# A change to a kernel

A Trainium2 kernel in raw Bass. Each change is traced through the code before it is run; then its result is given, and at the end why.

## The inputs

The reference program's inputs, by name, type and shape:

~~~text
x: float32 [8, 64, 512]
ctx_1024: float32 [8, 512, 512]
L0_xattn_Wg: float32 [512, 512]
L0_xattn_bg: float32 [512]
L0_xattn_Wo: float32 [512, 512]
L0_xattn_bo: float32 [512]
L0_attn_Wq: float32 [512, 512]
L0_attn_Wk: float32 [512, 512]
L0_attn_Wv: float32 [512, 512]
L0_attn_Wb: float32 [4, 512]
L0_attn_conv_q: float32 [512, 4]
L0_attn_conv_k: float32 [512, 4]
L0_attn_conv_v: float32 [512, 4]
L0_attn_fir_s: float32 [4, 128, 3]
L0_attn_fir_m: float32 [4, 128, 15]
L0_attn_fir_l: float32 [4, 128, 63]
L0_attn_gate_w: float32 [4, 5, 512]
L0_attn_gate_b: float32 [4, 5]
L0_attn_log_temp: float32 [4, 1]
L0_attn_eps_param: float32 [4, 1]
L0_attn_norm_w: float32 [128]
L0_attn_Wo: float32 [512, 512]
L0_ffn_gate_w: float32 [8, 512]
L0_ffn_gate_bias: float32 [8]
L0_ffn_w1: float32 [8, 512, 512]
L0_ffn_w3: float32 [8, 512, 512]
L0_ffn_w2: float32 [8, 512, 512]
L0_ffn_sw1: float32 [1024, 512]
L0_ffn_sw3: float32 [1024, 512]
L0_ffn_sw2: float32 [512, 1024]
~~~

## The kernel

This version passes the check below. Parts that the changes do not touch are left out, as marked.

~~~python
from contextlib import ExitStack
import numpy as np
import concourse.bass as bass
from concourse import mybir
P = 128
B, L, D = 8, 64, 512
TK = 512
H, DV = 4, 128
NT = B * L // P
PAIR = P // L
DC = D // P
NTOK = B * L
KS, KM, KL, KC = 3, 15, 63, 4
NE, NSH, FF = 8, 2, 512
# ... lines 15 to 18 left out
LEVELS = (2, 4, 8, 16, 32)
NPROB = 5
# ... lines 21 to 28 stand in the diff
R_GB = R_BO + D
R_TEMP = R_GB + H * NPROB
R_EPS = R_TEMP + H
R_RB = R_EPS + H
NROW = R_RB + NE
M_ID, M_STRICT, M_INCL, M_L1 = 0, 1, 2, 3
M_BEFORE = M_L1 + 1 + len(LEVELS)
NMASK = M_BEFORE + 1
TOPK = 2
NBLK = NTOK * TOPK // P + NE - 1
GB = 4
# ... lines 40 to 47 left out
ALU = mybir.AluOpType
ACT = mybir.ActivationFunctionType
# ... lines 50 to 56 stand in the diff
        def sem(name):
            return stack.enter_context(nc.semaphore(name))
        x = sb("x", [P, NT, D])
        xnT = sb("xnT", [P, DC, NTOK])
        early = sb("early", [P, 3, 2048])
        cols = sb("cols", [P, NCOL])
        rows = sb("rows", [P, NROW])
# ... lines 64 to 69 stand in the diff
            part = sb("part", [P, 3, 4, 512], held=before)
        xe = sb("xe", [P, 2, 2, DC, 512], F32R)
        wsp = sb("wsp", [P, 4, 2, 2048], F32R)
        xnr = sb("xnr", [P, 2, NT, D], F32R)
        hTs = sb("hTs", [P, 2, 2, 512], F32R)
        planes = sb("planes", [P, TOPK, NTOK])
        back = sb("back", [P, 2, NTOK], F32R)
# ... lines 77 to 81 left out
        masks = consts[:, 0:NMASK * P].rearrange("p (m n) -> p m n", n=P)
        bank = [stack.enter_context(nc.psum_tensor(f"bank{i}", [P, 512], F32)) for i in range(8)]
        ident = masks[:, M_ID, :]
        ctxT = [ring[:, t, 0:4096].rearrange("p (b c k) -> p b c k", b=PAIR, c=DC) for t in range(NT)]
        ctx = [ring[:, t, 4096:8192].rearrange("p (b c d) -> p b c d", b=PAIR, c=TK // P) for t in range(NT)]
        wgT, wox, xn = part[:, 0], part[:, 1], part[:, 2]
        yT = early[:, 0, :].rearrange("p (c n) -> p c n", c=DC)
# ... lines 89 to 94 stand in the diff
        vP, kP, qP, kbP = (ring[:, 1, 2048 * i:2048 * i + 2048].rearrange("p (h n) -> p h n", h=H) for i in range(4))
        plane = [vP, kP, qP]
# ... lines 97 to 104 stand in the diff
            at[0] += n
            assert at[0] <= 1330
            return small[:, at[0] - n:at[0]]
        stats = take(NT * 6).rearrange("p (t n) -> p t n", t=NT)
        mv = take(NT * 2).rearrange("p (t n) -> p t n", t=NT)
        rs_in, rs_y, rs_a, rs_b = take(32), take(32), take(32), take(32)
        half = take(32)
        ones = take(2)
        mx, mc, nb, c0s, sm, rsm = (take(NT) for _ in range(6))
        lg = take(NT * 24).rearrange("p (t n) -> p t n", t=NT)
        gt = take(NT * 20).rearrange("p (t n) -> p t n", t=NT)
        gtm = take(NT * H)
        beta = take(NT * H).rearrange("p (t h) -> p t h", t=NT)
        itemp, epsc, epsm = take(H), take(H), take(H)
        ktr = take(32)
        cc = take(NT * 24).rearrange("p (t n) -> p t n", t=NT)
        orr = take(H * NT)
# ... lines 122 to 136 left out
        rq = take(NT)
        ld_x = [sem(f"ld_x{t}") for t in range(NT)]
        ld_masks, ld_cols, ld_rows, ld_wg, ld_wox, ld_wqkv, ld_wod = (
# ... lines 140 to 151 stand in the diff
                 "mt_ready", "at_done", "at_ready", "tt1_ready", "t1_done", "t1_ready", "lt_ready", "yl_done",
                 "yl_ready", "z_done", "zt_done", "t_upd", "tt_upd", "u_done", "u_ready", "o_done", "d_ready",
                 "bc_done", "weighted", "o_ready", "osq_ready", "osum_done", "m_done", "x2_done", "rout_done",
                 "rout_read", "rexp_wanted", "rexp_done", "h1_done", "h3_done", "fsilu_done", "wod_scaled",
# ... lines 156 to 162 stand in the diff
            for_count[s.name] = for_count.get(s.name, 0) + 1
            ins.then_inc(s, 1)
            return for_count[s.name]
        def after(eng, ins, s):
            eng.wait_ge(s, signal(ins, s))
        PIECES = [("shared", w, e) for e in range(NSH) for w in range(3)]
# ... lines 169 to 195 left out
        def _(sp):
            sp.dma_start(x[:, 0], x_in[0]).then_inc(ld_x[0], 16)
            sp.dma_start(consts[:], masks_in).then_inc(ld_masks, 16)
            for t in range(1, NT):
                sp.dma_start(x[:, t], x_in[t]).then_inc(ld_x[t], 16)
# ... lines 201 to 206 stand in the diff
                if t == 0:
                    sp.dma_start(wox, wox_in).then_inc(ld_wox, 16)
            sp.wait_ge(S["oT_done"], 1)
            sp.dma_start(ring[:, 0, 0:6144], wqkv_in).then_inc(ld_wqkv, 16)
            sp.dma_start(ring[:, 0, 6144:8192], wod_in).then_inc(ld_wod, 16)
            sp.wait_ge(S["sumsq_done"], 2 * H)
            sp.wait_ge(S["proj_done"], NT)
            for i, (kind, which, n) in enumerate(PIECES):
                if i >= 3:
                    sp.wait_ge(S["w_hi"], i - 2)
                    sp.wait_ge(S["w_lo"], i - 2)
                if kind == "shared":
                    src = wffn_in[NE + n, :, 2048 * which:2048 * (which + 1)]
                else:
                    if i == 2 * NSH + NSH:
                        sp.wait_ge(S["expert_ready"], 1)
                    src = wffn_in[bass.ds(expert_of(sp, n), 1), :, 2048 * which:2048 * (which + 1)]
                    src = src.rearrange("o p n -> (o p) n")
                sp.dma_start(early[:, i % 3, :], src).then_inc(ld_raw[i % 3], 16)
                if i == 3:
                    sp.wait_ge(S["xr_lo"], 2 * NT)
                    sp.dma_start(iota[:], iota_in).then_inc(ld_iota, 16)
            for t in range(NT):
                sp.wait_ge(S["acc_done"], t + 1)
                sp.dma_start(out[t], x[:, t]).then_inc(stored, 16)
            sp.wait_ge(stored, 16 * NT)
        @block.gpsimd
        def _(pool):
# ... lines 235 to 247 stand in the diff
                        pool.wait_ge(S["mt_ready"], h + 1)
                    else:
                        pool.wait_ge(S["yl_done"], H * (l - 1) + h + 1)
                    m = masks[:, M_L1 + 1 + l, :].unsqueeze(1).broadcast_to([P, NT, P])
                    pool.tensor_tensor(lt[:, h].rearrange("p (t n) -> p t n", t=NT),
                                       mt[:, h].rearrange("p (t n) -> p t n", t=NT), m,
                                       ALU.mult).then_inc(S["lt_ready"], 1)
            for h in range(H):
                pool.wait_ge(S["weighted"], NPROB * (h + 1))
                after(pool, pool.tensor_tensor(branch[0][:, h], branch[0][:, h], branch[1][:, h], ALU.add), pool_step)
# ... lines 258 to 266 stand in the diff
                pe.wait_ge(S["xn_ready"], layer * NT + t + 1)
                if layer == 0 and t == 0:
                    pe.wait_ge(ld_masks, 16)
                if t >= 2:
                    pe.wait_ge(S["xnT_ready"], layer * NT + t - 1)
# ... lines 272 to 278 left out
            for t in range(NT):
                pe.wait_ge(S["xnT_ready"], t + 1)
                if t >= 2:
                    pe.wait_ge(S["yT_ready"], t - 1)
                for c in range(DC):
                    for e in range(DC):
# ... lines 285 to 295 stand in the diff
                if t >= 2:
                    pe.wait_ge(S["exp_done"], t - 1)
                for c in range(DC):
                    for b in range(PAIR):
                        last = pe.matmul(bank[5 + t % 2][b * L:(b + 1) * L, :],
                                         yT[:, c, t * P + b * L:t * P + (b + 1) * L], ctxT[t][:, b, c, :],
# ... lines 302 to 308 stand in the diff
                    last = pe.transpose(bank[7][:, k * P:(k + 1) * P], probs_b[:, t % 2, k * P:(k + 1) * P], ident)
                last.then_inc(S["pT_done"], 1)
                pe.wait_ge(S["pT_ready"], t + 1)
                pe.wait_ge(ld_ctx[t], 16)
# ... lines 313 to 326 stand in the diff
                pe.wait_ge(ld_wox, 16)
                if t < 2:
                    pe.wait_ge(S["yT_ready"], NT)
                else:
                    pe.wait_ge(S["x1_done"], t - 1)
# ... lines 332 to 337 left out
            for t in range(NT):
                values(t)
                if t + 2 < NT:
# ... lines 341 to 356 stand in the diff
                for t in range(NT):
                    last = pe.matmul(bank[4][:, 256 + NT * i + t:257 + NT * i + t], sq_b[:, i % 2, t * P:(t + 1) * P],
                                     ones[:, 0:1], start=True, stop=True)
                last.then_inc(S["sumsq_done"], 1)
            for g in range(3 * H):
                j, h = g // H, g % H
                if g >= 3:
                    pe.wait_ge(S["conv_done"], g - 2)
                for c in range(DC):
# ... lines 366 to 371 stand in the diff
                pe.wait_ge(S["silu_done"], h + 1)
                if h >= 2:
                    pe.wait_ge(S["bv_ready"], h - 1)
                for t in range(NT):
                    last = pe.transpose(bank[h % 2][:, t * P:(t + 1) * P], vP[:, h, t * P:(t + 1) * P], ident)
# ... lines 377 to 379 left out
            pe.wait_ge(S["cc_ready"], 1)
# ... lines 381 to 389 stand in the diff
                    pe.wait_ge(S["kb_ready"], h - 2)
                spread(bank[5 + h % 3][:, :], H * NPROB + h).then_inc(S["kb_done"], 1)
# ... lines 392 to 458 left out
            pe.wait_ge(S["firpe_kept"], H)
# ... lines 460 to 477 left out
                last.then_inc(S["osum_done"], 1)
# ... lines 479 to 487 stand in the diff
                transpose_tile(2, t)
            pe.wait_ge(S["x2_done"], NT * H)
            for t in range(NT):
                pe.wait_ge(S["xnT_ready"], 2 * NT + t + 1)
# ... lines 492 to 548 left out
            def gather(g):
                blocks = min(GB, NBLK - g * GB)
                width = blocks * P
# ... lines 552 to 599 left out
            def give_back(j):
# ... lines 601 to 606 left out
                last.then_inc(S["c_done"], 1)
# ... lines 608 to 622 left out
        def _(act):
# ... lines 624 to 630 stand in the diff
                               ACT.Copy).then_inc(S["xnT_ready"], 1)
            for t in range(NT):
                store_xnT(0, t)
            def exponentials(t):
                act.wait_ge(S["bias_ready"], t + 1)
                if t >= 2:
                    act.wait_ge(S["pT_done"], t - 1)
                act.activation(probs_b[:, t % 2, :], bank[5 + t % 2][:, :], ACT.Exp, bias=nb[:, t:t + 1],
                               accum_out=sm[:, t:t + 1]).then_inc(S["exp_done"], 1)
            exponentials(0)
            for t in range(NT):
                if t + 1 < NT:
# ... lines 643 to 657 stand in the diff
                    act.wait_ge(S["oT_done"], NT)
                j, h = g // H, g % H
                w = C_CONV + (j * H + h) * KC + KC - 1
                act.activation(plane[j][:, h], bank[5 + g % 3][:, :], ACT.Copy,
                               scale=cols[:, w:w + 1]).then_inc(S["lag0_done"], 1)
# ... lines 663 to 672 left out
            lag0(0)
# ... lines 674 to 682 stand in the diff
            for l in range(len(LEVELS)):
                for h in range(H):
# ... lines 685 to 688 left out
                    act.activation(yy[:, h], bank[n % 3][:, :], ACT.Copy).then_inc(S["yl_ready"], 1)
                    for k in fir_diags(n):
                        hh, lag = k // LAGS_PE, k % LAGS_PE + 1
                        w = C_FIR + hh * (KS + KM + KL) + KS + KM + KL - 1 - lag
                        if k >= 4:
                            act.wait_ge(S["diag_used"], k - 3)
                        act.activation(diag[:, k % 4, :], ident, ACT.Copy,
                                       scale=cols[:, w:w + 1]).then_inc(S["diag_ready"], 1)
                        if lag == LAGS_PE:
                            act.wait_ge(S["diag_used"], k + 1)
                            act.wait_ge(S["kk_done"], H)
                            act.activation(kbP[:, hh], bank[7][:, :], ACT.Copy).then_inc(S["firpe_kept"], 1)
# ... lines 701 to 755 left out
            def keep_gathered(g):
                width = min(GB, NBLK - g * GB) * P
# ... lines 758 to 767 left out
            for j in range(NBLK + 1):
# ... lines 769 to 772 left out
                if j >= 1:
# ... lines 774 to 776 left out
                    act.activation(hTs[:, (j - 1) % 2, 0, :], bank[2][:, :], ACT.Copy).then_inc(S["hT_hi"], 1)
                if j + 1 < NBLK:
                    high(("routed", 1, j + 1))
                if j >= 1:
                    act.wait_ge(S["ye_done"], j)
                    act.wait_ge(S["gw_ready"], j)
                    if j >= 3:
                        act.wait_ge(S["c_done"], j - 2)
                    act.activation(yes[:, (j - 1) % 2, 0, :], bank[3][:, :], ACT.Copy,
                                   scale=gw[:, j - 1:j]).then_inc(S["ye_hi"], 1)
# ... lines 787 to 791 left out
        def _(dve):
# ... lines 793 to 824 stand in the diff
                do(dve.tensor_tensor(x[:, t, :], x[:, t, :], rows[:, R_BO:R_BO + D], ALU.add))
            def score_bias(t):
                dve.wait_ge(S["s_done"], t + 1)
                do(dve.tensor_reduce(mx[:, t:t + 1], bank[5 + t % 2][:, :], AX, ALU.max))
                do(dve.tensor_tensor(mc[:, t:t + 1], mx[:, t:t + 1], c0s[:, t:t + 1], ALU.add))
                dve.tensor_tensor(nb[:, t:t + 1], c0s[:, t:t + 1], mc[:, t:t + 1],
                                  ALU.subtract).then_inc(S["bias_ready"], 1)
# ... lines 832 to 843 stand in the diff
            for t in range(NT):
# ... lines 845 to 847 left out
                    score_bias(t + 2)
# ... lines 849 to 885 stand in the diff
                                  ALU.mult).then_inc(S["wod_scaled"], 1)
            def lagged(dst, src, w, lag):
                d = dst.rearrange("p (b l) -> p b l", b=B)[:, :, lag:L]
                s = src.rearrange("p (b l) -> p b l", b=B)[:, :, 0:L - lag]
# ... lines 890 to 912 left out
            streams = [fir_steps(S["fir_even"], (0, 2)), fir_steps(S["fir_odd"], (1, 3))]
            def fir(n):
                for _ in range(n):
                    for stream in streams:
                        next(stream, None)
            def add_fir_pe(h):
                dve.wait_ge(S["firpe_kept"], h + 1)
                dve.wait_ge(*fir_end[h])
                d, src = (v.rearrange("p (b l) -> p b l", b=B)[:, :, 1:] for v in (branch[2][:, h], kbP[:, h]))
                dve.tensor_tensor(d, d, src, ALU.add).then_inc(S["firpe_added"], 1)
            for g in range(3 * H):
                j, h = g // H, g % H
                dve.wait_ge(S["lag0_done"], g + 1)
                for lag in range(1, KC):
                    w = C_CONV + (j * H + h) * KC + KC - 1 - lag
                    ins = lagged(plane[j][:, h], bank[5 + g % 3][:, :], cols[:, w:w + 1], lag)
                    if lag < KC - 1:
                        do(ins)
                    else:
# ... lines 932 to 937 stand in the diff
                dve.tensor_tensor(bv[:, h].rearrange("p (t n) -> p t n", t=NT),
                                  bank[h % 2][:, :].rearrange("p (t n) -> p t n", t=NT),
# ... lines 940 to 947 stand in the diff
                do(dve.tensor_copy(cc[:, t, 0:20], gt[:, t, :]))
                ins = dve.tensor_tensor(cc[:, t, 3:20:NPROB], gt[:, t, 3:20:NPROB], ktr3[:, t, H:2 * H], ALU.mult)
                if t < NT - 1:
                    do(ins)
                else:
# ... lines 953 to 959 stand in the diff
                dve.wait_ge(S["kk_done"], h + 1)
                for t in range(NT):
                    s = slice(t * P, (t + 1) * P)
                    ins = dve.scalar_tensor_tensor(out=mt[:, h, s], in0=bank[h][:, s],
# ... lines 964 to 973 left out
                dve.tensor_tensor(t3, eye, t3, ALU.subtract).then_inc(S["tt1_ready"], 1)
            for h in range(H):
                dve.wait_ge(S["at_done"], h + 1)
                for t in range(NT):
                    s = slice(t * P, (t + 1) * P)
                    ins = dve.scalar_tensor_tensor(out=att[:, h, s], in0=bank[4 + h][:, s],
# ... lines 980 to 985 left out
            for l in range(len(LEVELS)):
                for h in range(H):
# ... lines 988 to 994 left out
                    dve.tensor_tensor(tt[:, h], tt[:, h], bank[4 + 2 * (h % 2)][:, :],
                                      ALU.subtract).then_inc(S["tt_upd"], 1)
# ... lines 997 to 999 left out
            dve.wait_ge(S["firpe_added"], H)
            for h in range(H):
                for i, dst in enumerate((branch[0], branch[1], branch[2], tm, vP)):
                    if i == 3:
                        dve.wait_ge(S["d_ready"], h + 1)
                    dve.wait_ge(S["bc_done"], h * NPROB + i + 1)
                    dve.tensor_tensor(dst[:, h], dst[:, h], bank[(h * NPROB + i) % 4][:, :],
                                      ALU.mult).then_inc(S["weighted"], 1)
            def low(p):
                i = number[p]
                dve.wait_ge(S["w_hi"], i + 1)
                dve.tensor_tensor(wsp[:, (i + 2) % 4, 1, :], early[:, i % 3, :], wsp[:, (i + 2) % 4, 0, :].bitcast(F32),
                                  ALU.subtract).then_inc(S["w_lo"], 1)
# ... lines 1013 to 1031 stand in the diff
                dve.tensor_tensor(xnr[:, 1, t, :], xn[:, t, :], xnr[:, 0, t, :].bitcast(F32),
                                  ALU.subtract).then_inc(S["xr_lo"], 1)
                dve.wait_ge(S["xr_hi"], 2 * t + 2)
                dve.tensor_tensor(xe[:, 0, 1, :, ts], xnT[:, :, ts], xe[:, 0, 0, :, ts].bitcast(F32),
                                  ALU.subtract).then_inc(S["xr_lo"], 1)
# ... lines 1037 to 1112 left out
            def make_pick(g):
                width = min(GB, NBLK - g * GB) * P
# ... lines 1115 to 1117 left out
                for t in range(NT):
                    do(dve.tensor_scalar(pick[:, t, 0:width], iota[:, 0:width], slotg[:, g, 0, t:t + 1], None,
                                         ALU.is_equal))
                    ins = dve.scalar_tensor_tensor(out=pick[:, t, 0:width], in0=iota[:, 0:width],
# ... lines 1122 to 1150 left out
            for j in range(NBLK + 1):
# ... lines 1152 to 1163 left out
                if j >= 1:
                    dve.wait_ge(S["ye_hi"], j)
                    dve.scalar_tensor_tensor(out=yes[:, (j - 1) % 2, 1, :], in0=bank[3][:, :], scalar=gw[:, j - 1:j],
                                             in1=yes[:, (j - 1) % 2, 0, :].bitcast(F32), op0=ALU.mult,
                                             op1=ALU.subtract).then_inc(S["ye_lo"], 1)
# ... lines 1169 to 1173 left out
            dve.wait_ge(S["c_done"], NBLK)
            for t in range(NT):
                dve.tensor_tensor(x[:, t, :], x[:, t, :], bank[4 + t][:, :], ALU.add).then_inc(S["acc_done"], 1)
def kernel(**inputs):
# ... lines 1178 to 1180 left out
    def chunks(w):
        return w.reshape(-1, P, w.shape[1]).transpose(1, 0, 2).reshape(P, -1)
    ctx = a["ctx_1024"]
    by_tile = ctx.reshape(NT, PAIR, TK // P, P, D).transpose(0, 3, 1, 2, 4).reshape(NT, P, -1)
    byT = ctx.transpose(0, 2, 1).reshape(NT, PAIR, DC, P, TK).transpose(0, 3, 1, 2, 4).reshape(NT, P, -1)
    fir = np.concatenate([a[f"L0_attn_fir_{s}"].transpose(1, 0, 2) for s in "sml"], axis=2)
# ... lines 1187 to 1193 stand in the diff
    w3 = list(a["L0_ffn_w3"]) + list(a["L0_ffn_sw3"].reshape(NSH, FF, D))
    w2 = list(a["L0_ffn_w2"]) + list(a["L0_ffn_sw2"].reshape(D, NSH, FF).transpose(1, 0, 2))
    i, j = np.meshgrid(np.arange(P), np.arange(P), indexing="ij")
    same = i // L == j // L
    merge = [(i // (2 * m) == j // (2 * m)) & (i // m % 2 == 0) & (j // m % 2 == 1) for m in (1,) + LEVELS]
    masks = np.stack([i == j, same & (i < j), same & (i <= j)] + merge + [i < j], axis=1).reshape(P, -1)
    row_no = np.arange(P)[:, None]
    masks = np.concatenate([masks, np.broadcast_to(P * np.arange(NT), (P, NT)),
                            np.broadcast_to(np.arange(NBLK), (P, NBLK)),
                            row_no + P * np.arange(NBLK)[None, :]], axis=1).astype(np.float32)
    arrays = {
# ... lines 1205 to 1210 left out
        "wod_in": chunks(a["L0_attn_Wo"].T),
        "wffn_in": np.stack([np.concatenate([chunks(p.T), chunks(q.T), chunks(r.T)], axis=1)
                             for p, q, r in zip(w1, w3, w2)]),
        "cols_in": cols,
# ... lines 1215 to 1220 stand in the diff
    args = [nc.dram_tensor(k, v.shape, mybir.dt.from_np(v.dtype), kind="ExternalInput").ap() for k, v in arrays.items()]
    args.append(nc.dram_tensor("out", (NT, P, D), F32, kind="ExternalOutput").ap())
# ... lines 1223 to 1225 left out
~~~

## The check

Each version is built for the chip and then run in the instruction-level simulator with its race detector on. The run must end, and the outputs must be finite and agree with the reference within bounds. A version can fail by a data race, a semaphore race, a deadlock, NaN or inf, wrong values, a read of memory that it has not written, or a refusal by the build. The simulator fills memory that was never written with NaN and refuses most reads of bytes that still belong to an earlier tile.

## Change 1, to the kernel above

~~~diff
--- before.py
+++ after.py
@@ -21,8 +21,7 @@
 C_CONV = 0
 C_FIR = C_CONV + 3 * H * KC
 C_NORM = C_FIR + H * (KS + KM + KL)
-C_BG = C_NORM + 1
-C_GATE = C_BG + DC
+C_GATE = C_NORM + 1
 C_ROUT = C_GATE + DC * 24
 NCOL = C_ROUT + DC * NE
 R_BO = 0
@@ -50,7 +49,7 @@
 AX = mybir.AxisListType.X
 FIRS = ((KS, 0), (KM, KS), (KL, KS + KM))
 def perceiver_block(nc, x_in, ctx_in, ctxT_in, wg_in, wox_in, wqkv_in, wod_in, wffn_in, cols_in, rows_in,
-                    masks_in, iota_in, out):
+                    masks_in, iota_in, bg_in, out):
     with ExitStack() as stack:
         def sb(name, shape, dt=F32, held=stack):
             return held.enter_context(nc.sbuf_tensor(name, shape, dt))
@@ -64,6 +63,7 @@
         consts = sb("consts", [P, NCONST])
         small = sb("small", [P, 1330])
         gate_r = sb("gate_r", [P, NT, 2 * NE], F32R)
+        ident_r = sb("ident_r", [P, 24], F32R)
         expert_i = sb("expert_i", [P, NBLK], I32)
         with ExitStack() as before:
             ring = sb("ring", [P, 4, 8192], held=before)
@@ -89,6 +89,8 @@
         probs_b = early[:, 1, 0:1024].rearrange("p (i n) -> p i n", i=2)
         probsT_b = early[:, 1, 1024:2048].rearrange("p (i n) -> p i n", i=2)
         oT_b = early[:, 2, 0:1024].rearrange("p (i n) -> p i n", i=2)
+        o_b = early[:, 2, 1024:2048].rearrange("p (i n) -> p i n", i=2)
+        bgrow, bgprod = o_b[:, 0, :], o_b[:, 1, :]
         sq_b = early[:, 2, 1024:2048].rearrange("p (i n) -> p i n", i=2)
         wqkv = ring[:, 0, 0:6144].rearrange("p (j c n) -> p j c n", j=3, c=DC)
         wod = ring[:, 0, 6144:8192].rearrange("p (h n) -> p h n", h=H)
@@ -97,8 +99,8 @@
         mt, lt, tt, att = (ring[:, 2, 2048 * i:2048 * i + 2048].rearrange("p (h n) -> p h n", h=H) for i in range(4))
         tm, yy, bv = (ring[:, 3, 2048 * i:2048 * i + 2048].rearrange("p (h n) -> p h n", h=H) for i in range(3))
         sq2 = ring[:, 3, 6144:7168].rearrange("p (i n) -> p i n", i=2)
-        ct = ring[0:24, 3, 7168:7680]
-        diag = ring[:, 3, 7680:8192].rearrange("p (i n) -> p i n", i=4)
+        ct = back[0:24]
+        diag = rows[:, R_BO:R_BO + 512].rearrange("p (i n) -> p i n", i=4)
         branch = [part[:, i] for i in range(3)]
         at = [0]
         def take(n):
@@ -140,12 +142,13 @@
             sem(n) for n in ("ld_masks", "ld_cols", "ld_rows", "ld_wg", "ld_wox", "ld_wqkv", "ld_wod"))
         ld_ctxT = [sem(f"ld_ctxT{t}") for t in range(NT)]
         ld_ctx = [sem(f"ld_ctx{t}") for t in range(NT)]
+        ld_bg = sem("ld_bg")
         ld_raw = [sem(f"ld_raw{i}") for i in range(3)]
         ld_iota = sem("ld_iota")
         stored = sem("stored")
         dve_step, act_step, pool_step = sem("dve_step"), sem("act_step"), sem("pool_step")
         names = ("pow_wanted", "pow_done", "pool_consts", "xn_ready", "xT_done", "xnT_ready", "y_done", "yT_ready",
-                 "c0_done", "c0_read", "s_done", "bias_ready", "exp_done", "p_ready", "pT_done", "pT_ready",
+                 "s_done", "bias_ready", "exp_done", "pT_done", "pT_ready",
                  "oT_done", "oT_ready", "proj_done", "x1_done", "gate_done", "gate_read", "gate_exp_wanted",
                  "gate_exp_done", "qkv_done", "lag0_done", "conv_done", "silu_done", "sq_done", "sumsq_done",
                  "vt_done", "bv_ready", "cc_ready", "ct_done", "ct_ready", "kb_done", "kb_ready", "kk_done",
@@ -156,7 +159,7 @@
                  "w_hi", "w_lo", "xr_hi", "xr_lo", "sel_ready", "pos_done", "expert_ready", "slot_ready",
                  "plane_done", "plane_ready", "prod_ready", "sh_hi", "sh_lo", "sd_done", "pick_ready", "gx_done",
                  "gx_ready", "hr_done", "hT_hi", "hT_lo", "ye_done", "gw_ready", "ye_hi", "ye_lo", "back_ready",
-                 "c_done", "acc_done", "fir_even", "fir_odd", "firpe_kept", "firpe_added", "diag_ready", "diag_used")
+                 "c_done", "acc_done", "c0_ready", "identr_ready", "rs_ready", "pv_done", "o_kept", "ct_lo", "fir_even", "fir_odd", "firpe_kept", "firpe_added", "diag_ready", "diag_used")
         S = {n: sem(n) for n in names}
         for_count = {}
         def signal(ins, s):
@@ -201,6 +204,7 @@
             sp.dma_start(wgT, wg_in).then_inc(ld_wg, 16)
             sp.dma_start(cols[:], cols_in).then_inc(ld_cols, 16)
             sp.dma_start(rows[:], rows_in).then_inc(ld_rows, 16)
+            sp.dma_start(bgrow, bg_in).then_inc(ld_bg, 16)
             for t in range(NT):
                 sp.dma_start(ring[:, t, 0:4096], ctxT_in[t]).then_inc(ld_ctxT[t], 16)
                 sp.dma_start(ring[:, t, 4096:8192], ctx_in[t]).then_inc(ld_ctx[t], 16)
@@ -235,13 +239,13 @@
             pool.memset(half[:], -0.5).then_inc(S["pool_consts"], 1)
             pool.memset(ones[:], 1.0).then_inc(S["pool_consts"], 1)
             pool.wait_ge(S["pool_consts"], 2)
-            def power(n, width):
+            def power(n, lo, width):
                 pool.wait_ge(S["pow_wanted"], n)
-                pool.tensor_tensor(rs_y[:, 0:width], rs_in[:, 0:width], half[:, 0:width],
+                pool.tensor_tensor(rs_y[:, lo:lo + width], rs_in[:, lo:lo + width], half[:, 0:width],
                                    ALU.pow).then_inc(S["pow_done"], 1)
             for t in range(2 * NT):
-                power(t + 1, 1)
-            power(2 * NT + 1, 32)
+                power(t + 1, t % NT, 1)
+            power(2 * NT + 1, 0, 32)
             for l in range(len(LEVELS)):
                 for h in range(H):
                     if l == 0:
@@ -258,9 +262,9 @@
                 after(pool, pool.tensor_tensor(branch[2][:, h], branch[2][:, h], tm[:, h], ALU.add), pool_step)
                 after(pool, pool.tensor_tensor(branch[0][:, h], branch[0][:, h], branch[2][:, h], ALU.add), pool_step)
                 pool.tensor_tensor(branch[0][:, h], branch[0][:, h], vP[:, h], ALU.add).then_inc(S["o_ready"], 1)
-            power(2 * NT + 2, 16)
-            for t in range(NT):
-                power(2 * NT + 3 + t, 1)
+            power(2 * NT + 2, 0, 16)
+            for t in range(NT):
+                power(2 * NT + 3 + t, t, 1)
         @block.tensor
         def _(pe):
             def transpose_tile(layer, t):
@@ -285,11 +289,6 @@
                         last = pe.matmul(bank[2 + t % 2][:, c * P:(c + 1) * P], wgT[:, e, c * P:(c + 1) * P],
                                          xnT[:, e, t * P:(t + 1) * P], start=(e == 0), stop=(e == DC - 1))
                 last.then_inc(S["y_done"], 1)
-            for t in range(NT):
-                for e in range(DC):
-                    last = pe.matmul(bank[4][:, t:t + 1], xnT[:, e, t * P:(t + 1) * P], cols[:, C_BG + e:C_BG + e + 1],
-                                     start=(e == 0), stop=(e == DC - 1))
-                last.then_inc(S["c0_done"], 1)
             def scores(t):
                 pe.wait_ge(S["yT_ready"], t + 1)
                 pe.wait_ge(ld_ctxT[t], 16)
@@ -302,7 +301,7 @@
                                          start=(c == 0), stop=(c == DC - 1))
                 last.then_inc(S["s_done"], 1)
             def values(t):
-                pe.wait_ge(S["p_ready"], t + 1)
+                pe.wait_ge(S["exp_done"], t + 1)
                 if t >= 1:
                     pe.wait_ge(S["pT_ready"], t)
                 for k in range(TK // P):
@@ -313,14 +312,19 @@
                 if t < 2:
                     pe.wait_ge(S["xnT_ready"], NT)
                 else:
-                    pe.wait_ge(S["oT_ready"], t - 1)
+                    pe.wait_ge(S["o_kept"], t - 1)
+                for k in range(TK // P):
+                    for b in range(PAIR):
+                        last = pe.matmul(bank[t % 2][b * L:(b + 1) * L, :],
+                                         probsT_b[:, t % 2, k * P + b * L:k * P + (b + 1) * L], ctx[t][:, b, k, :],
+                                         start=(k == 0), stop=(k == TK // P - 1))
+                last.then_inc(S["pv_done"], 1)
+            def turn_values(t):
+                pe.wait_ge(S["o_kept"], t + 1)
+                if t >= 1:
+                    pe.wait_ge(S["oT_ready"], t)
                 for c in range(DC):
-                    for b in range(PAIR):
-                        for k in range(TK // P):
-                            last = pe.matmul(bank[t % 2][:, c * P + b * L:c * P + (b + 1) * L],
-                                             ctx[t][:, b, k, c * P:(c + 1) * P],
-                                             probsT_b[:, t % 2, k * P + b * L:k * P + (b + 1) * L],
-                                             start=(k == 0), stop=(k == TK // P - 1))
+                    last = pe.transpose(bank[4][:, c * P:(c + 1) * P], o_b[:, t % 2, c * P:(c + 1) * P], ident)
                 last.then_inc(S["oT_done"], 1)
             def project(t):
                 pe.wait_ge(S["oT_ready"], t + 1)
@@ -341,16 +345,20 @@
                     scores(t + 2)
                 if t >= 1:
                     project(t - 1)
+                turn_values(t)
             project(NT - 1)
-            pe.wait_ge(S["oT_ready"], NT)
+            pe.wait_ge(S["o_kept"], NT)
             for t in range(NT):
                 transpose_tile(1, t)
-            for t in range(NT):
-                pe.wait_ge(S["xnT_ready"], NT + t + 1)
-                for c in range(DC):
-                    last = pe.matmul(bank[4][:, 32 + 24 * t:56 + 24 * t], xnT[:, c, t * P:(t + 1) * P],
-                                     cols[:, C_GATE + 24 * c:C_GATE + 24 * (c + 1)], start=(c == 0), stop=(c == DC - 1))
-                last.then_inc(S["gate_done"], 1)
+            pe.wait_ge(S["xnT_ready"], 2 * NT)
+            def gate_logits():
+                pe.wait_ge(S["x1_done"], NT)
+                for t in range(NT):
+                    for c in range(DC):
+                        last = pe.matmul(bank[3][:, 24 * t:24 * (t + 1)], xnT[:, c, t * P:(t + 1) * P],
+                                         cols[:, C_GATE + 24 * c:C_GATE + 24 * (c + 1)],
+                                         start=(c == 0), stop=(c == DC - 1))
+                    last.then_inc(S["gate_done"], 1)
             pe.wait_ge(ld_wqkv, 16)
             def sumsq(i):
                 pe.wait_ge(S["sq_done"], i + 1)
@@ -366,6 +374,8 @@
                     last = pe.matmul(bank[5 + g % 3][:, :], wqkv[:, j, c, h * P:(h + 1) * P], xnT[:, c, :],
                                      start=(c == 0), stop=(c == DC - 1))
                 last.then_inc(S["qkv_done"], 1)
+                if g == H:
+                    gate_logits()
                 if g >= H + 2:
                     sumsq(g - H - 2)
             for h in range(H):
@@ -381,9 +391,12 @@
             for t in range(NT):
                 last = pe.transpose(bank[3][0:24, t * P:(t + 1) * P], cc[:, t, :], ident)
             last.then_inc(S["ct_done"], 1)
-            pe.wait_ge(S["ct_ready"], 1)
+            pe.wait_ge(S["ct_lo"], 1)
             def spread(dst, row):
-                return pe.matmul(dst, masks[0:24, M_ID, row:row + 1].broadcast_to([24, P]), ct, start=True, stop=True)
+                pick_row = ident_r[0:24, row:row + 1].broadcast_to([24, P])
+                pe.wait_ge(S["identr_ready"], 1)
+                pe.matmul(dst, pick_row, ct[:, 0, :], start=True, stop=False)
+                return pe.matmul(dst, pick_row, ct[:, 1, :], start=False, stop=True)
             for h in range(H):
                 pe.wait_ge(S["conv_done"], 3 * H)
                 if h >= 3:
@@ -479,9 +492,9 @@
             pe.wait_ge(S["wod_scaled"], H)
             for n in range(NT * H):
                 t, h = n // H, n % H
-                if n >= 3:
-                    pe.wait_ge(S["x2_done"], n - 2)
-                pe.matmul(bank[4 + n % 3][:, :], branch[0][:, h, t * P:(t + 1) * P], wod[:, h, :],
+                if n >= 4:
+                    pe.wait_ge(S["x2_done"], n - 3)
+                pe.matmul(bank[3 + n % 4][:, :], branch[0][:, h, t * P:(t + 1) * P], wod[:, h, :],
                           start=True, stop=True).then_inc(S["m_done"], 1)
             pe.wait_ge(S["weighted"], H * NPROB)
             for t in range(NT):
@@ -624,7 +637,7 @@
             def store_xnT(layer, t):
                 act.wait_ge(S["xT_done"], layer * NT + t + 1)
                 if layer == 1:
-                    act.wait_ge(S["c0_done"], NT)
+                    act.wait_ge(S["y_done"], NT)
                 if layer == 2:
                     act.wait_ge(S["qkv_done"], 3 * H)
                 act.activation(xnT[:, :, t * P:(t + 1) * P], bank[t % 2][:, :].rearrange("p (c n) -> p c n", c=DC),
@@ -643,15 +656,23 @@
                     exponentials(t + 1)
                 act.wait_ge(S["pT_done"], t + 1)
                 if t >= 2:
+                    act.wait_ge(S["pv_done"], t - 1)
+                act.activation(probsT_b[:, t % 2, :], bank[7][:, :], ACT.Copy).then_inc(S["pT_ready"], 1)
+                act.wait_ge(S["pv_done"], t + 1)
+                act.wait_ge(S["rs_ready"], t + 1)
+                if t >= 2:
                     act.wait_ge(S["oT_done"], t - 1)
-                act.activation(probsT_b[:, t % 2, :], bank[7][:, :], ACT.Copy).then_inc(S["pT_ready"], 1)
+                act.activation(o_b[:, t % 2, :], bank[t % 2][:, :], ACT.Copy,
+                               scale=rsm[:, t:t + 1]).then_inc(S["o_kept"], 1)
             for t in range(NT):
                 store_xnT(1, t)
-            act.wait_ge(S["gate_exp_wanted"], 1)
-            after(act, act.activation(itemp, rows[:, R_TEMP:R_TEMP + H], ACT.Exp, scale=-1.0), act_step)
-            act.activation(beta, lg[:, :, 20:24], ACT.Exp, scale=-1.0).then_inc(S["gate_exp_done"], 1)
-            act.wait_ge(S["gate_exp_wanted"], 2)
-            act.activation(gt, gt, ACT.Exp).then_inc(S["gate_exp_done"], 1)
+            def gate_exp(n):
+                act.wait_ge(S["gate_exp_wanted"], n)
+                if n == 1:
+                    after(act, act.activation(itemp, rows[:, R_TEMP:R_TEMP + H], ACT.Exp, scale=-1.0), act_step)
+                    act.activation(beta, lg[:, :, 20:24], ACT.Exp, scale=-1.0).then_inc(S["gate_exp_done"], 1)
+                else:
+                    act.activation(gt, gt, ACT.Exp).then_inc(S["gate_exp_done"], 1)
             def lag0(g):
                 act.wait_ge(S["qkv_done"], g + 1)
                 if g == 0:
@@ -674,9 +695,11 @@
             for g in range(1, 3 * H):
                 lag0(g)
                 silu(g - 1)
+                if g in (H + 2, H + 3):
+                    gate_exp(g - H - 1)
             silu(3 * H - 1)
             act.wait_ge(S["ct_done"], 1)
-            act.activation(ct, bank[3][0:24, :], ACT.Copy).then_inc(S["ct_ready"], 1)
+            act.activation(ct[:, 0, :], bank[3][0:24, :], ACT.Copy).then_inc(S["ct_ready"], 1)
             for h in range(H):
                 act.wait_ge(S["t1_done"], h + 1)
                 act.activation(tm[:, h], bank[h][:, :], ACT.Copy).then_inc(S["t1_ready"], 1)
@@ -793,32 +816,42 @@
             pow_count = [0]
             def do(ins):
                 after(dve, ins, dve_step)
-            def rsqrt(dst, width):
-                a, b, v, y = (r[:, 0:width] for r in (rs_a, rs_b, rs_in, rs_y))
+            def rsqrt(dst, lo, width):
+                a, b, v, y = (r[:, lo:lo + width] for r in (rs_a, rs_b, rs_in, rs_y))
                 pow_count[0] += 1
                 dve.wait_ge(S["pow_done"], pow_count[0])
                 do(dve.tensor_tensor(a, v, y, ALU.mult))
                 do(dve.tensor_tensor(b, a, y, ALU.mult))
                 do(dve.tensor_scalar(a, b, -0.5, 1.5, ALU.mult, ALU.add))
                 do(dve.tensor_tensor(dst, a, y, ALU.mult))
-            def layernorm(layer, t):
+            def begin_norm(t):
                 do(dve.bn_stats(stats[:, t, :], x[:, t, :]))
                 do(dve.bn_aggr(mv[:, t, :], stats[:, t, :]))
-                after(dve, dve.tensor_scalar(rs_in[:, 0:1], mv[:, t, 1:2], 1e-5, None, ALU.add), S["pow_wanted"])
-                rsqrt(rq[:, t:t + 1], 1)
+                dve.tensor_scalar(rs_in[:, t:t + 1], mv[:, t, 1:2], 1e-5, None, ALU.add).then_inc(S["pow_wanted"], 1)
+            def end_norm(layer, t):
+                rsqrt(rq[:, t:t + 1], t, 1)
                 if layer >= 1:
                     dve.wait_ge(S["xT_done"], (layer - 1) * NT + t + 1)
                 dve.tensor_scalar(xn[:, t, :], x[:, t, :], mv[:, t, 0:1], rq[:, t:t + 1], ALU.subtract,
                                   ALU.mult).then_inc(S["xn_ready"], 1)
             for t in range(NT):
                 dve.wait_ge(ld_x[t], 16)
-                layernorm(0, t)
+                begin_norm(t)
+                if t >= 1:
+                    end_norm(0, t - 1)
+            end_norm(0, NT - 1)
+            dve.wait_ge(ld_bg, 16)
+            dve.wait_ge(S["xn_ready"], NT)
+            for t in range(NT):
+                after(dve, dve.tensor_tensor_reduce(out=bgprod, in0=xn[:, t, :], in1=bgrow, scale=1.0, scalar=0.0,
+                                                    op0=ALU.mult, op1=ALU.add, accum_out=c0s[:, t:t + 1]),
+                      S["c0_ready"])
+            dve.wait_ge(ld_masks, 16)
+            dve.tensor_copy(ident_r[:], ident[:, 0:24]).then_inc(S["identr_ready"], 1)
             for t in range(NT):
                 dve.wait_ge(S["y_done"], t + 1)
                 dve.tensor_copy(yT[:, :, t * P:(t + 1) * P],
                                 bank[2 + t % 2][:, :].rearrange("p (c n) -> p c n", c=DC)).then_inc(S["yT_ready"], 1)
-            dve.wait_ge(S["c0_done"], NT)
-            after(dve, dve.tensor_copy(c0s, bank[4][:, 0:NT]), S["c0_read"])
             dve.wait_ge(ld_rows, 16)
             for t in range(NT):
                 dve.wait_ge(S["xn_ready"], NT)
@@ -832,12 +865,10 @@
             def add_projection(t):
                 dve.wait_ge(S["proj_done"], t + 1)
                 after(dve, dve.tensor_tensor(x[:, t, :], x[:, t, :], bank[2 + t % 2][:, :], ALU.add), S["x1_done"])
-                layernorm(1, t)
+                begin_norm(t)
             def normalise(t):
                 dve.wait_ge(S["exp_done"], t + 1)
-                do(dve.reciprocal(rsm[:, t:t + 1], sm[:, t:t + 1]))
-                dve.tensor_scalar(probs_b[:, t % 2, :], probs_b[:, t % 2, :], rsm[:, t:t + 1], None,
-                                  ALU.mult).then_inc(S["p_ready"], 1)
+                dve.reciprocal(rsm[:, t:t + 1], sm[:, t:t + 1]).then_inc(S["rs_ready"], 1)
             score_bias(0)
             normalise(0)
             score_bias(1)
@@ -849,37 +880,43 @@
                 dve.wait_ge(S["oT_done"], t + 1)
                 if t >= 2:
                     dve.wait_ge(S["proj_done"], t - 1)
-                dve.tensor_copy(oT_b[:, t % 2, :], bank[t % 2][:, :]).then_inc(S["oT_ready"], 1)
+                dve.tensor_copy(oT_b[:, t % 2, :], bank[4][:, :]).then_inc(S["oT_ready"], 1)
                 if t >= 1:
                     add_projection(t - 1)
+                if t >= 2:
+                    end_norm(1, t - 2)
             add_projection(NT - 1)
-            dve.wait_ge(S["gate_done"], NT)
-            after(dve, dve.tensor_copy(lg, bank[4][:, 32:32 + 24 * NT].rearrange("p (t n) -> p t n", t=NT)),
-                  S["gate_exp_wanted"])
-            dve.wait_ge(S["gate_exp_done"], 1)
-            do(dve.tensor_scalar(beta, beta, 1.0, None, ALU.add))
-            do(dve.reciprocal(beta, beta))
-            gt4 = gt.rearrange("p t (h n) -> p t h n", h=H)
+            end_norm(1, NT - 2)
+            end_norm(1, NT - 1)
             def over_tokens(ap, n):
                 return ap.unsqueeze(1).broadcast_to([P, NT, n])
-            do(dve.tensor_tensor(gt, lg[:, :, 0:20], over_tokens(rows[:, R_GB:R_GB + 20], 20), ALU.add))
-            for t in range(NT):
-                g3 = gt[:, t, :].rearrange("p (h n) -> p h n", h=H)
-                do(dve.tensor_tensor(g3, g3, itemp.unsqueeze(2).broadcast_to([P, H, NPROB]), ALU.mult))
             gth = gt.rearrange("p t (h n) -> p (t h) n", h=H)
-            do(dve.tensor_reduce(gtm, gth, AX, ALU.max))
             spreadm = gtm.unsqueeze(2).broadcast_to([P, NT * H, NPROB])
-            after(dve, dve.tensor_tensor(gth, gth, spreadm, ALU.subtract), S["gate_exp_wanted"])
-            dve.wait_ge(S["gate_exp_done"], 2)
-            do(dve.tensor_reduce(gtm, gth, AX, ALU.add))
-            do(dve.reciprocal(gtm, gtm))
-            do(dve.tensor_tensor(gth, gth, spreadm, ALU.mult))
-            do(dve.tensor_scalar(epsc, rows[:, R_EPS:R_EPS + H], 0.0, 0.2, ALU.max, ALU.min))
-            do(dve.tensor_scalar(epsm, epsc, -float(NPROB), 1.0, ALU.mult, ALU.add))
-            for t in range(NT):
-                g3 = gt[:, t, :].rearrange("p (h n) -> p h n", h=H)
-                do(dve.tensor_tensor(g3, g3, epsm.unsqueeze(2).broadcast_to([P, H, NPROB]), ALU.mult))
-                do(dve.tensor_tensor(g3, g3, epsc.unsqueeze(2).broadcast_to([P, H, NPROB]), ALU.add))
+            def gating_1():
+                dve.wait_ge(S["gate_done"], NT)
+                after(dve, dve.tensor_copy(lg, bank[3][:, 0:24 * NT].rearrange("p (t n) -> p t n", t=NT)),
+                      S["gate_exp_wanted"])
+            def gating_2():
+                dve.wait_ge(S["gate_exp_done"], 1)
+                do(dve.tensor_scalar(beta, beta, 1.0, None, ALU.add))
+                do(dve.reciprocal(beta, beta))
+                do(dve.tensor_tensor(gt, lg[:, :, 0:20], over_tokens(rows[:, R_GB:R_GB + 20], 20), ALU.add))
+                for t in range(NT):
+                    g3 = gt[:, t, :].rearrange("p (h n) -> p h n", h=H)
+                    do(dve.tensor_tensor(g3, g3, itemp.unsqueeze(2).broadcast_to([P, H, NPROB]), ALU.mult))
+                do(dve.tensor_reduce(gtm, gth, AX, ALU.max))
+                after(dve, dve.tensor_tensor(gth, gth, spreadm, ALU.subtract), S["gate_exp_wanted"])
+            def gating_3():
+                dve.wait_ge(S["gate_exp_done"], 2)
+                do(dve.tensor_reduce(gtm, gth, AX, ALU.add))
+                do(dve.reciprocal(gtm, gtm))
+                do(dve.tensor_tensor(gth, gth, spreadm, ALU.mult))
+                do(dve.tensor_scalar(epsc, rows[:, R_EPS:R_EPS + H], 0.0, 0.2, ALU.max, ALU.min))
+                do(dve.tensor_scalar(epsm, epsc, -float(NPROB), 1.0, ALU.mult, ALU.add))
+                for t in range(NT):
+                    g3 = gt[:, t, :].rearrange("p (h n) -> p h n", h=H)
+                    do(dve.tensor_tensor(g3, g3, epsm.unsqueeze(2).broadcast_to([P, H, NPROB]), ALU.mult))
+                    do(dve.tensor_tensor(g3, g3, epsc.unsqueeze(2).broadcast_to([P, H, NPROB]), ALU.add))
             for h in range(H):
                 dve.wait_ge(ld_wod, 16)
                 dve.tensor_scalar(wod[:, h, :], wod[:, h, :], cols[:, C_NORM:C_NORM + 1], None,
@@ -932,6 +969,12 @@
                         ins.then_inc(S["conv_done"], 1)
                 if g >= 3:
                     fir(1)
+                if g == H + 1:
+                    gating_1()
+                if g == H + 2:
+                    gating_2()
+                if g == H + 3:
+                    gating_3()
             fir(4)
             for h in range(H):
                 dve.wait_ge(S["vt_done"], h + 1)
@@ -940,8 +983,8 @@
                                   beta[:, :, h:h + 1].broadcast_to([P, NT, P]), ALU.mult).then_inc(S["bv_ready"], 1)
             dve.wait_ge(S["sumsq_done"], 2 * H)
             after(dve, dve.tensor_scalar(rs_in[:, 0:32], bank[4][:, 256:288], 1e-6, None, ALU.add), S["pow_wanted"])
-            fir(3)
-            rsqrt(ktr, 32)
+            fir(5)
+            rsqrt(ktr, 0, 32)
             ktr3 = ktr.rearrange("p (i t) -> p t i", t=NT)
             for t in range(NT):
                 do(dve.tensor_tensor(cc[:, t, 20:24], beta[:, t, :], ktr3[:, t, 0:H], ALU.mult))
@@ -953,7 +996,10 @@
                     ins.then_inc(S["cc_ready"], 1)
             for h in range(H):
                 if h == 0:
-                    fir(3)
+                    dve.wait_ge(S["ct_ready"], 1)
+                    dve.tensor_tensor(ct[:, 1, :], bank[3][0:24, :], ct[:, 0, :].bitcast(F32),
+                                      ALU.subtract).then_inc(S["ct_lo"], 1)
+                    fir(2)
                 dve.wait_ge(S["kb_done"], h + 1)
                 dve.tensor_tensor(kbP[:, h], kP[:, h], bank[5 + h % 3][:, :], ALU.mult).then_inc(S["kb_ready"], 1)
             for h in range(H):
@@ -1013,19 +1059,20 @@
             dve.wait_ge(S["osum_done"], H)
             after(dve, dve.tensor_scalar(rs_in[:, 0:16], bank[7][:, 0:16], 1.0 / DV, 1e-5, ALU.mult, ALU.add),
                   S["pow_wanted"])
-            rsqrt(orr, 16)
+            rsqrt(orr, 0, 16)
             for t in range(NT):
                 for h in range(H):
                     n = t * H + h
                     dve.wait_ge(S["m_done"], n + 1)
-                    after(dve, dve.scalar_tensor_tensor(out=x[:, t, :], in0=bank[4 + n % 3][:, :],
+                    after(dve, dve.scalar_tensor_tensor(out=x[:, t, :], in0=bank[3 + n % 4][:, :],
                                                         scalar=orr[:, n:n + 1], in1=x[:, t, :], op0=ALU.mult,
                                                         op1=ALU.add), S["x2_done"])
-                layernorm(2, t)
-                if t == 1:
-                    low(PIECES[0])
-                if t == 2:
-                    low(PIECES[1])
+                begin_norm(t)
+                if t >= 1:
+                    end_norm(2, t - 1)
+            low(PIECES[0])
+            end_norm(2, NT - 1)
+            low(PIECES[1])
             for t in range(NT):
                 ts = slice(t * P, (t + 1) * P)
                 dve.wait_ge(S["xr_hi"], 2 * t + 1)
@@ -1187,7 +1234,7 @@
     conv = np.stack([a[f"L0_attn_conv_{s}"].reshape(H, P, KC) for s in "vkq"]).transpose(2, 0, 1, 3)
     wgate = np.concatenate([a["L0_attn_gate_w"].reshape(H * NPROB, D), a["L0_attn_Wb"]]).T
     cols = np.concatenate([conv.reshape(P, -1), fir.reshape(P, -1), a["L0_attn_norm_w"].reshape(P, 1),
-                           a["L0_xattn_bg"].reshape(DC, P).T, chunks(wgate), chunks(a["L0_ffn_gate_w"].T)], axis=1)
+                           chunks(wgate), chunks(a["L0_ffn_gate_w"].T)], axis=1)
     row = np.concatenate([a["L0_xattn_bo"], a["L0_attn_gate_b"].ravel(), a["L0_attn_log_temp"].ravel(),
                           a["L0_attn_eps_param"].ravel(), a["L0_ffn_gate_bias"]])
     w1 = list(a["L0_ffn_w1"]) + list(a["L0_ffn_sw1"].reshape(NSH, FF, D))
@@ -1215,6 +1262,7 @@
         "rows_in": np.broadcast_to(row, (P, NROW)),
         "masks_in": masks,
         "iota_in": np.broadcast_to(np.arange(512, dtype=np.float32), (P, 512)),
+        "bg_in": np.broadcast_to(a["L0_xattn_bg"], (P, D)),
     }
     arrays = {k: np.ascontiguousarray(v) for k, v in arrays.items()}
     nc = bacc.Bacc("TRN2", target_bir_lowering=False, num_devices=1)
~~~

### Trace

1. The diff in order.
- `C_BG` goes and `C_GATE` moves down by DC. `bg_in` and `ident_r` [P,24] F32R are new.
- `o_b`, `bgrow` and `bgprod` lie on `early[:, 2, 1024:2048]`, beside `sq_b`.
- `ct` moves to `back[0:24]` and `diag` to `rows[:, 0:512]`.
- Semaphores: `ld_bg, c0_ready, identr_ready, rs_ready, pv_done, o_kept, ct_lo` in; `c0_done, c0_read, p_ready` out.
- `power` takes a column. The c0 matmuls in bank 4 go.
- `values` now yields tokens by D in `bank[t % 2]`; `turn_values` transposes through bank 4.
- Gate logits move to bank 3 at g == 4. `spread` becomes two F32R matmuls. The m loop uses banks 3 to 6.
- ACT gains the `o_b` copy, and `gate_exp` moves into the lag loop.
- DVE splits the layernorm, computes c0, splits gating in three, writes `ct[:, 1]`, and changes fir counts and the place of `low`.
- The host drops bg from `cols` and adds `bg_in`.

2. Columns. The host order is conv, fir, norm, wgate, router gate. `C_GATE = C_NORM + 1` and `C_ROUT = C_GATE + DC*24` agree with it.

3. Space. `ident_r` adds 96 bytes and `cols` loses 16. Ring path: x 8192, xnT 8192, early 24576, cols 501*4=2004, rows 548*4=2192, consts 1314*4=5256 if NCONST is the masks' width, small 5320, gate_r 256, ident_r 96, expert_i 60, ring 131072, part 24576. The sum is 211792, against about 212992 usable. The other path has tiles in lines left out, so its total cannot be formed; growth is 80 bytes.

4. Aliases. xe 32768, wsp 65536, xnr 16384, hTs 8192, planes 4096 and back 4096 bytes add up to ring's 131072. If they follow the freed ring, `back` lies on ring slot 3, elements 7168 to 8191. Does the new `ct` clash with `diag`? Those bytes are the old ct and diag, and diag now lives in `rows`. `bv` and `sq2` end at 7168, so `ct` [24,2,512] has the place to itself.

5. `diag` over the bo row. Its last printed reader is `do(dve.tensor_tensor(x..., rows[:, R_BO:R_BO + D]...))`, which DVE waits out long before `bias_ready`, on which ACT waits. R_GB starts at 512, past diag. No clash.

6. c0. `dve.wait_ge(ld_bg, 16)` and `dve.wait_ge(S["xn_ready"], NT)` precede the reduces. Column e of the old bg held bg[e*128+p], so the row product gives the same dot product. Each reduce is waited through `c0_ready`, so reuse of `bgprod` is ordered. ACT's first `o_b` write needs `rs_ready` 1, later on DVE, so `bgrow` has been read.

7. Waits lost with c0. ACT's `store_xnT(1)` now waits `y_done` NT, and the y matmuls are the only remaining PE readers of layer 0 xnT. The removed PE block held no wait of its own. DVE's view of cols comes through PE signals such as `y_done`, which stay. PE's own cols wait would stand in lines left out.

8. Norm pipeline. `begin_norm(t)` writes `rs_in[:, t]`, and pool's nth power uses column (n-1) mod 4. `end_norm(0, 0)` waits `pow_done` 1, the right tile; the last waits 4. Layer 1 waits 5 to 8, ktr 9, orr 10, layer 2 11 to 14, and pool issues the same sequence. rs_in[:,t] is rewritten only after the earlier power was awaited. `mv` and x are rewritten after `xn_ready` NT. Counts match.

9. Attention, t=0. PE `values(0)` waits `exp_done` 1, transposes to bank 7, waits `pT_ready` 1, and writes bank 0. With k outside b, does `start` for b=1 clear b=0? The Trainium skill's PSUM page says the clear covers only the quadrants written; rows 0-63 and 64-127 are different quadrants. ACT waits `pv_done` 1 and `rs_ready` 1, then writes `o_b[0]` with a per-token scale, which replaces the normalised probs. `turn_values(0)` waits `o_kept` 1.

10. t=2. `values(2)` waits `o_kept` 1, so bank 0 was copied out. ACT rewrites `probsT_b[0]` after `pv_done` 1 and `o_kept` reuses `o_b[0]` after `oT_done` 1. Bank 4 is rewritten after `oT_ready` 2. `oT_b[0]` waits `proj_done` 1. At t=3 the same with one more; then layer 1 transposes wait `o_kept` 4. Slots are guarded throughout.

11. Deadlock there? DVE iteration 0 runs to `oT_done` 1. PE reaches it through values(0), scores(2) and `o_kept` 1, and ACT needs only `bias_ready` 2 and `rs_ready` 1, both from before the loop. At t=1 `project(0)` needs `oT_ready` 1, and ACT's `exponentials(2)` needs `bias_ready` 3 from DVE iteration 0. Lines 845-847 are partly hidden, but `score_bias(t + 2)` shows before `oT_done`. No cycle.

12. `sq_b` over `o_b`: ACT's `lag0(0)` waits `oT_done` NT. SP's wqkv load after `oT_done` 1 follows `values(0)`, the last reader of ring slot 0.

13. Gate logits. PE waits `x1_done` NT, so bank 3 was read. It computes after g=4. DVE does g=5, then `gating_1`. ACT at g=6 does lag0(6), silu(5), gate_exp(1). DVE g=6 needs `lag0_done` 7, issued before that, then `gating_2` needs `gate_exp_done` 1. ACT g=7: silu(6), gate_exp(2); DVE `gating_3` then goes on. Bank 3 is next written for ct after `cc_ready`, behind the DVE read. Layer 2 stores wait `qkv_done` 3H, so xnT stays intact.

14. ct. ACT writes hi and signals `ct_ready`; DVE then subtracts and signals `ct_lo`; PE waits on it. Both reads of bank 3 are sequential, not concurrent. hi plus lo times a one-hot F32R row restores the values; rows reach 23 of 24 columns. `ident_r` is written after `ld_masks`, and `spread` waits `identr_ready`. Whether a zero-step F32R stationary operand is refused, the Trainium skill does not say; the fp32 form used the same broadcast.

15. m loop. Is bank 3 still held by the spread of index 19 (19 % 4 = 3)? The wait `weighted` H*NPROB stands after the loop. Pool, however, waits `weighted` 20 before `o_ready` 4, and the m matmuls read the `branch[0]` that pool completes. PE's osum loop sits ahead of them; its waits are in lines left out, so the `osq_ready` link is not visible. Within the loop, n=4 waits `x2_done` 1, and n=15 waits 12: right for four banks.

16. `low(PIECES[0])` moves later but still before `end_norm(2, 3)`; it needs `w_hi` 1. The old order needed `w_hi` 2 before the last norm, so the demand is weaker. fir totals go from 6 to 7 in the two places, and `next(stream, None)` tolerates surplus.

17. No printed line yields a fault. The riskiest access is the m write to bank 3, closed by `pool.wait_ge(S["weighted"], NPROB * (h + 1))` through `o_ready`; after it come the F32R broadcast and hidden space. The forecast is a pass.

Verdict before the run: it passes the check (chance of passing: 77 in 100).

### Result

The version passed the check.

## Why change 1 passed

A near version failed with a data race:

~~~text
PsumBankConflict: PSUM bank conflict (core 0): DVE READ(bank4) and the earlier PE WRITE(bank4) both use PSUM bank 4, partitions 0-31, and nothing orders them: the earlier instruction is PE instruction #256 and engine DVE is only synchronized with PE instructions through #248.
Prior Instruction I-988 :  PE Matmult out=[dt.float32@bank4_set+259:[[512, 128], [1, 1]]] in=[dt.float32@small_set+192:[[1330, 128], [1, 1]], dt.float32@early_set+5504:[[6144, 128], [1, 128]]] start_tensor_calc=True stop_tensor_calc=True tile_size=(128, 128) tile_position=(0, 0)  update:S[sumsq_done]++1
[cut]
~~~

From that version to this one:

~~~diff
--- before.py
+++ after.py
@@ -353,7 +353,8 @@
             pe.wait_ge(S["xnT_ready"], 2 * NT)
             def gate_logits():
+                pe.wait_ge(S["x1_done"], NT)
                 for t in range(NT):
                     for c in range(DC):
-                        last = pe.matmul(bank[4][:, 32 + 24 * t:56 + 24 * t], xnT[:, c, t * P:(t + 1) * P],
+                        last = pe.matmul(bank[3][:, 24 * t:24 * (t + 1)], xnT[:, c, t * P:(t + 1) * P],
                                          cols[:, C_GATE + 24 * c:C_GATE + 24 * (c + 1)],
                                          start=(c == 0), stop=(c == DC - 1))
@@ -894,5 +895,5 @@
             def gating_1():
                 dve.wait_ge(S["gate_done"], NT)
-                after(dve, dve.tensor_copy(lg, bank[4][:, 32:32 + 24 * NT].rearrange("p (t n) -> p t n", t=NT)),
+                after(dve, dve.tensor_copy(lg, bank[3][:, 0:24 * NT].rearrange("p (t n) -> p t n", t=NT)),
                       S["gate_exp_wanted"])
             def gating_2():
~~~

The gate logits now run late, inside the q/k/v loop, next to `sumsq`, which writes `bank[4][:, 256 + NT * i + t:...]`.
PE enters g=6 once `conv_done` is 4, computes that group and issues `sumsq(0)`. DVE may still be in `gating_1` after g=5, since PE waits for nothing from that read.
The lines that keep this right are `bank[3][:, 24 * t:24 * (t + 1)]` on PE and `bank[3][:, 0:24 * NT]` in `gating_1`. Disjoint columns of one bank still conflict, so the pair needs another bank or a wait that orders it; this version takes another bank.

The near version kept both in bank 4. Its message names a PE write at `bank4_set+259`, with inputs at `small_set+192` and `early_set+5504`. Column 259 is i=0, t=3, and 5504 = 4096 + 1024 + 384, so this is the last matmul of `sumsq(0)`. The cut text does not print the DVE read, but it is the `lg` copy: the later printed read of these columns, for `ktr`, waits `sumsq_done` 2H, and the `lg` copy is the only DVE read that the repair moves to another bank.

Bank 3 is free there. Its projection reads ended before `x1_done` reached NT, and its next writer, the `cc` transpose, waits `cc_ready`, which DVE signals after the copy. `conv_done` at g=4 already implies the `x1_done` wait, so the bank choice decides. The rule is in the message and the PSUM skill page.

The trace in hindsight. The forecast was right. Step 13 decided it: it closes bank 3 on both sides of the `lg` copy. It never asks why the logits left bank 4, and no step sets `sumsq` at g=6 against `gating_1`, the pair the near run exposes. Step 17 ranks the m write to bank 3 as riskiest instead.

One statement in step 8 is too wide: column (n-1) mod 4 holds for powers 1 to 8 only, while powers 9 and 10 start at column 0 and powers 11 to 14 use column n-11, as `power(2 * NT + 3 + t, t, 1)` shows; the match with DVE stands. The recount gives 211792 bytes, `ct` at slot 3 elements 7168 to 8191, spread rows up to 23, and fir totals 6 to 7.

Steps 3, 7, 11 and 15 rested partly on left-out lines, and step 14 on an open rule. The pass settles for this check the space, the zero-step F32R operand and the order before the m writes; on a chip these are not run.

To carry over. When a matmul group is moved into a loop, list every other PE writer of its PSUM bank that can run before the reader on the other engine finishes. Separate columns do not help: where the two accesses share a 32-partition quadrant, the bank must differ or a wait must order the pair.
